# A change to a kernel

A Trainium2 kernel in raw Bass. Each change is traced through the code before it is run; then its result is given, and at the end why.

## The inputs

From the reference program:

~~~python
kernel_name = 'mk_adj_resnorm_d1_adj_512_d124f0'
_drawn_inputs = setup_inputs
def setup_inputs(seed: int = 0):
    np.random.seed(seed)
    _w = jnp.asarray
    def _rec_inputs():
        import jax
        import jax.numpy as jnp
        _gk = jax.random.key(seed)
        x = -0.0005963 + 1.001 * jax.random.normal(jax.random.fold_in(_gk, 1), (3327, 512), jnp.float32)
        _w = (1.0 + jnp.arange(3327, dtype=jnp.float32)) ** -0.5
        _w = _w / _w.mean()
        _pij = jnp.clip(0.00480914 * _w[:, None] * _w[None, :], 0.0, 1.0)
        _a = jax.random.uniform(jax.random.fold_in(_gk, 2), (3327, 3327)) < _pij
        _af = _a.astype(jnp.float32)
        adj = _af
        return x, adj
    x, adj = _rec_inputs()
    def _L0_gnn_setup():
        import jax, jax.numpy as jnp
        import numpy as np
        N = 6144
        D_IN = 512
        D_OUT = 512
        DENSITY = 0.005
        key = jax.random.key(seed)
        ks = jax.random.split(key, 12)
        x = jax.random.normal(ks[0], (N, D_IN), dtype=jnp.float32)
        adj_a = (jax.random.uniform(ks[1], (N, N)) < DENSITY).astype(jnp.float32)
        adj_b = (jax.random.uniform(ks[2], (N, N)) < DENSITY).astype(jnp.float32)
        W_sa = jax.random.normal(ks[3], (D_IN, D_OUT), dtype=jnp.float32) * (1.414 / np.sqrt(D_IN + D_OUT))
        a_sa = jax.random.normal(ks[4], (1, 2 * D_OUT), dtype=jnp.float32) * (1.414 / np.sqrt(1 + 2 * D_OUT))
        stdv = 1.0 / np.sqrt(D_OUT)
        W_gcnb = jax.random.uniform(ks[5], (D_IN, D_OUT), minval=-stdv, maxval=stdv, dtype=jnp.float32)
        b_gcnb = jax.random.uniform(ks[6], (D_OUT,), minval=-stdv, maxval=stdv, dtype=jnp.float32)
        s = 1.0 / np.sqrt(2 * D_IN)
        Wa = jax.random.uniform(ks[7], (1, 2 * D_IN), minval=-s, maxval=s, dtype=jnp.float32)
        ba = jax.random.uniform(ks[8], (1,), minval=-s, maxval=s, dtype=jnp.float32)
        Wb = jax.random.uniform(ks[9], (1, 2 * D_IN), minval=-s, maxval=s, dtype=jnp.float32)
        bb = jax.random.uniform(ks[10], (1,), minval=-s, maxval=s, dtype=jnp.float32)
        return {'x': x, 'adj_a': adj_a, 'adj_b': adj_b, 'W_sa': W_sa, 'a_sa': a_sa, 'W_gcnb': W_gcnb, 'b_gcnb': b_gcnb, 'Wa': Wa, 'ba': ba, 'Wb': Wb, 'bb': bb}
    _L0_gnn_all = _L0_gnn_setup()
    _L0_gnn_in = {k: v for k, v in _L0_gnn_all.items() if k in ('W_sa', 'a_sa', 'W_gcnb', 'b_gcnb', 'Wa', 'ba', 'Wb', 'bb', )}
    del _L0_gnn_all
    return {
        "x": x,
        "adj": adj,
        "L0_gnn_W_sa": _L0_gnn_in["W_sa"],
        "L0_gnn_a_sa": _L0_gnn_in["a_sa"],
        "L0_gnn_W_gcnb": _L0_gnn_in["W_gcnb"],
        "L0_gnn_b_gcnb": _L0_gnn_in["b_gcnb"],
        "L0_gnn_Wa": _L0_gnn_in["Wa"],
        "L0_gnn_ba": _L0_gnn_in["ba"],
        "L0_gnn_Wb": _L0_gnn_in["Wb"],
        "L0_gnn_bb": _L0_gnn_in["bb"],
    }
def setup_inputs(seed=0):
    import zlib
    import numpy as np
    out = dict(_drawn_inputs(seed))
    spreads = {}
    factors = {'L0_gnn_a_sa': 3.283, 'L0_gnn_b_gcnb': 21.63, 'L0_gnn_Wa': 3.196}
    for name, (base, spread) in spreads.items():
        noise = np.random.default_rng([zlib.crc32(name.encode()), seed]).standard_normal(out[name].shape)
        drawn = base * np.exp(spread * noise) if base else spread * noise
        out[name] = jnp.asarray(drawn.astype(out[name].dtype))
    for name, factor in factors.items():
        out[name] = (out[name] * factor).astype(out[name].dtype)
    return out
~~~

## The kernel

This version passes the check below. Parts that the changes do not touch are left out, as marked.

~~~python
from contextlib import ExitStack
import concourse.bass as bass
from concourse import mybir
ALU = mybir.AluOpType
ACT = mybir.ActivationFunctionType
AX_X = mybir.AxisListType.X
F32 = mybir.dt.float32
F32R = mybir.dt.float32r
BF16 = mybir.dt.bfloat16
P = 128
SLOPE = 0.01
EPS_ATTN = 1e-5
EPS_NORM = 1e-5
RING = 3
E_RING = 2
STAGES = 4
def chunks_of(tiles):
# ... lines 18 to 30 stand in the diff
            return ctx.enter_context(nc.sbuf_tensor(name, shape, dt))
        def psum(name, shape):
            return ctx.enter_context(nc.psum_tensor(name, shape, F32))
        def sem(name):
            return ctx.enter_context(nc.semaphore(name))
        x_hi = sb("x_hi", [P, TILES, D], F32R)
        x_lo = sb("x_lo", [P, TILES, D], F32R)
        w_hi = sb("w_hi", [P, 2, KT, D], F32R)
        w_lo = sb("w_lo", [P, 2, KT, D], F32R)
        width = [CHUNKS[s][1] for s in range(RING)]
        adj = [sb(f"adj{s}", [P, width[s], P]) for s in range(RING)]
        adj_r = [sb(f"adj_r{s}", [P, width[s], P], F32R) for s in range(RING)]
        e_hi = [sb(f"e_hi{s}", [P, width[s], P], F32R) for s in range(RING)]
        e_lo = [sb(f"e_lo{s}", [P, width[s], P], F32R) for s in range(RING)]
        e_raw = [sb(f"e_raw{s}", [P, max(width), P]) for s in range(E_RING)]
        esum = sb("esum", [P, 2, NC, P])
        zt_hi = sb("zt_hi", [P, 2, D], F32R)
        zt_lo = sb("zt_lo", [P, 2, D], F32R)
        work = sb("work", [P, STAGES, D])
        stage = [work[:, n, :] for n in range(STAGES)]
# ... lines 51 to 60 stand in the diff
        ones = sb("ones", [P, P])
        diag = sb("diag", [P, P])
# ... lines 63 to 75 stand in the diff
        factor = sb("factor", [P, 8])
        scratch = sb("scratch", [P, 16])
        norm = sb("norm", [P, 2, 2])
        z1 = [psum(f"z1_{n}", [P, D]) for n in range(2)]
        z2 = [psum(f"z2_{n}", [P, D]) for n in range(2)]
        zt = [psum(f"zt_{n}", [P, D]) for n in range(2)]
        proj = psum("proj", [P, D])
        misc = psum("misc", [P, D])
        l_psum = misc[:, 0:P]
        den_psum = misc[:, P:P + 1]
        staged = [sem(f"staged{n}") for n in range(STAGES)]
        vectors = sem("vectors")
        a_loaded = sem("a_loaded")
        bias_loaded = sem("bias_loaded")
        adj_loaded = [sem(f"adj_loaded{s}") for s in range(RING)]
# ... lines 91 to 97 stand in the diff
        cols_held = sem("cols_held")
        row_joined, row_dots, diag_ready = sem("row_joined"), sem("row_dots"), sem("diag_ready")
# ... lines 100 to 107 stand in the diff
        y_steps, stats_ready = sem("y_steps"), sem("stats_ready")
        factor_ready, moment_steps, norm_ready, y_ready = (sem(n) for n in ("factor_ready", "moment_steps",
                                                                            "norm_ready", "y_ready"))
        block = ctx.enter_context(nc.Block())
# ... lines 112 to 125 stand in the diff
            return isinstance(t, int) and t == LAST
        def has_older(t):
            return not isinstance(t, int) or t >= 2
        def x_rows(t):
            if isinstance(t, int):
                return x_hi[:, t, :].bitcast(F32), x_lo[:, t, :].bitcast(F32)
            return tuple(v[:, bass.ds(t, 1), :].rearrange("p o d -> p (o d)").bitcast(F32) for v in (x_hi, x_lo))
        @block.sync
# ... lines 134 to 182 stand in the diff
                sp.wait_ge(stored[n], 16 * TILES // 2)
        @block.gpsimd
        def _(pool):
            nc.gpsimd.memset(ident[:, :], 0.0).then_inc(ident_zero, 1)
            pool.wait_ge(ident_zero, 1)
            nc.gpsimd.affine_select(out=ident[:, :], in_=ident[:, :], compare_op=ALU.not_equal, fill=1.0, base=0,
                                    pattern=[[-1, P]], channel_multiplier=1).then_inc(ident_ready, 1)
            nc.gpsimd.memset(ones[:, :], 1.0).then_inc(ones_ready, 1)
            for n, value in enumerate((0.5, 1.0 / D, 0.25, EPS_NORM, -0.5, 1.5, 1.0)):
# ... lines 192 to 198 stand in the diff
                                        ALU.subtract).then_inc(w_lo_ready, 1)
            for m in range(2):
                for k in range(KT):
                    split_w(k, m)
            def moments(t, parity):
                s, m = stats[:, parity, :], scratch
                pool.wait_ge(stats_ready, t + 1)
                steps = [
                    (m[:, 0:2], s[:, 1:3], s[:, 4:6], ALU.add),
                    (m[:, 2:3], s[:, 1:2], s[:, 4:5], ALU.subtract),
                    (m[:, 3:4], m[:, 2:3], m[:, 2:3], ALU.mult),
                    (m[:, 4:6], m[:, 0:2], factor[:, 0:2], ALU.mult),
                    (m[:, 6:7], m[:, 3:4], factor[:, 2:3], ALU.mult),
                    (m[:, 7:8], m[:, 5:6], m[:, 6:7], ALU.add),
                    (m[:, 8:9], m[:, 7:8], factor[:, 3:4], ALU.add),
                    (m[:, 9:10], m[:, 8:9], factor[:, 4:5], ALU.pow),
                    (m[:, 10:11], m[:, 9:10], m[:, 9:10], ALU.mult),
                    (m[:, 11:12], m[:, 10:11], m[:, 8:9], ALU.mult),
                    (m[:, 12:13], m[:, 11:12], factor[:, 4:5], ALU.mult),
                    (m[:, 13:14], m[:, 12:13], factor[:, 5:6], ALU.add),
                    (norm[:, parity, 1:2], m[:, 13:14], m[:, 9:10], ALU.mult),
                    (norm[:, parity, 0:1], m[:, 4:5], factor[:, 6:7], ALU.mult),
                ]
                for n, (dst, a, b, op) in enumerate(steps):
                    if n:
                        pool.wait_ge(moment_steps, t * (len(steps) - 1) + n)
# ... lines 225 to 238 stand in the diff
                j, n = CHUNKS[c]
                e = e_raw[c % E_RING]
# ... lines 241 to 247 stand in the diff
                                                bias=r_col[:, j + k:j + k + 1])
                ins.then_inc(relu_done, 1)
                act.wait_ge(relu_done, t * NC + (c + 1))
                for k in range(n):
                    ins = nc.scalar.activation(e[:, k, :], e[:, k, :], ACT.Exp, scale=SLOPE - 1.0,
# ... lines 253 to 261 stand in the diff
                for g in range(2):
                    nc.scalar.activation(denom[:, parity, g:g + 1], gate_z[:, g:g + 1], ACT.Exp, scale=-1.0,
# ... lines 264 to 331 stand in the diff
                since(pe, denoms, t)
                for c in range(NC):
# ... lines 334 to 403 stand in the diff
                    nc.vector.tensor_tensor(x_lo[:, jt, :], stage[item % STAGES], x_hi[:, jt, :].bitcast(F32),
# ... lines 405 to 411 stand in the diff
                dve.wait_ge(row_joined, t + 1)
                dot(x_row[:, :], v_l[:, :], 1.0, 0.0, row_cols[:, parity, 2:3], row_dots, t * 3)
                for g in range(2):
                    dot(x_row[:, :], w_gate[:, g, 1, :], -1.0, gate_bias[:, g:g + 1], row_cols[:, parity, g:g + 1],
                        row_dots, t * 3 + (g + 1))
                since(dve, l_spread, t)
                dve.wait_ge(row_dots, t * 3 + 3)
                nc.vector.tensor_scalar(diag[:, :], ident[:, :], row_cols[:, parity, 2:3], None, ALU.mult) \
                    .then_inc(diag_ready, 1)
            def hold_cols(t, parity):
                nc.vector.tensor_copy(held_cols[:, :], row_cols[:, parity, :]).then_inc(cols_held, 1)
            def l_copy(t, parity):
                dve.wait_ge(l_spread, t + 1)
                nc.vector.tensor_copy(l_row[:, parity, :], l_psum).then_inc(l_ready, 1)
            def parts(t, parity, c):
                n = CHUNKS[c][1]
                s = c % RING
# ... lines 429 to 439 stand in the diff
                    .then_inc(e_lo_ready, 1)
                if c == 0:
                    since(dve, den_ready, t - 1)
# ... lines 443 to 483 stand in the diff
                dve.wait_ge(tanh_ready, t + 1)
                nc.vector.scalar_tensor_tensor(y[parity], y[parity], 0.5, lo, ALU.mult, ALU.add).then_inc(y_steps, 1)
                dve.wait_ge(y_steps, t * 2 + 1)
                nc.vector.scalar_tensor_tensor(y[parity], y[parity], 0.5, hi, ALU.add, ALU.add).then_inc(y_steps, 1)
                dve.wait_ge(y_steps, t * 2 + 2)
                nc.vector.bn_stats(stats[:, parity, :], y[parity]).then_inc(stats_ready, 1)
            def normalise(t, parity):
# ... lines 491 to 509 stand in the diff
                        if has_older(t):
                            add_bias(t - 2, parity)
# ... lines 512 to 536 stand in the diff
def kernel(x, adj, L0_gnn_W_sa, L0_gnn_a_sa, L0_gnn_W_gcnb, L0_gnn_b_gcnb, L0_gnn_Wa, L0_gnn_ba, L0_gnn_Wb,
           L0_gnn_bb):
    import numpy as np
    import concourse.bacc as bacc
    from concourse.bass_utils import run_bass_kernel_spmd
    x = np.asarray(x)
    adj = np.asarray(adj)
    nodes, d = x.shape
    tiles = -(-nodes // P)
    x_pad = np.zeros((tiles * P, d), x.dtype)
    x_pad[:nodes] = x
    adj_pad = np.zeros((tiles * P, tiles * P), adj.dtype)
    adj_pad[:nodes, :nodes] = adj
    adj_t = adj_pad.reshape(tiles, P, tiles, P).transpose(0, 3, 2, 1)
    arrays = {
# ... lines 552 to 558 stand in the diff
        "ba": np.asarray(L0_gnn_ba).reshape(1, 1),
        "wb": np.asarray(L0_gnn_Wb),
        "bb": np.asarray(L0_gnn_bb).reshape(1, 1),
    }
    arrays = {f"{name}_dram": np.ascontiguousarray(a) for name, a in arrays.items()}
# ... lines 564 to 566 left out
    out = nc.dram_tensor("out_dram", (tiles, P, d), F32, kind="ExternalOutput").ap()
    adj_resnorm_kernel(nc, *args, out)
    r = run_bass_kernel_spmd(nc, [arrays], core_ids=[0])
    return np.asarray(r.results[0]["out_dram"]).reshape(tiles * P, d)[:nodes]
~~~

## The check

Each version is built for the chip and then run in the instruction-level simulator with its race detector on. The run must end, and the outputs must be finite and agree with the reference within bounds. A version can fail by a data race, a semaphore race, a deadlock, NaN or inf, wrong values, a read of memory that it has not written, or a refusal by the build. The simulator fills memory that was never written with NaN and refuses most reads of bytes that still belong to an earlier tile. The race detector takes semaphore waits and drains, with what follows from them, as order. Queue order serves between TensorE's matmuls and transposes, except in the row-tile case below; on another engine it does not order a compute instruction's write after an earlier compute instruction's read, whatever the distance. It also counts as data races, when nothing orders them, two engines on one PSUM bank and 32-partition quadrant, reads included; two matmuls from different row tiles of one tiling mode into one bank and quadrant; and two Pool instructions in which different Q7 cores both read or both write the same 16 partitions, the cores being counted from each operand's start partition. A wait on an engine's compute instruction covers its earlier compute instructions. Most reads of SBUF or PSUM bytes last written under another tensor's name are refused, padding included.

## Change 1, to the kernel above

~~~diff
--- before.py
+++ after.py
@@ -18,13 +18,19 @@
     sizes = [5, 4, 4, 5, 4, 4]
     assert sum(sizes) == tiles and len(sizes) % RING == 0 and len(sizes) % E_RING == 0
     return [(sum(sizes[:c]), n) for c, n in enumerate(sizes)]
-def adj_resnorm_kernel(nc, x, adj_t, w_sa, a_sa, w_gcnb, b_gcnb, wa, ba, wb, bb, out):
+def groups_of(tiles):
+    sizes = [3] * 8 + [2]
+    assert sum(sizes) == tiles and 2 * len(sizes) % RING == 0
+    return [(sum(sizes[:g]), n) for g, n in enumerate(sizes)]
+def adj_resnorm_kernel(nc, x, adj_t, w_sa, w_sa_t, a_sa, w_gcnb, b_gcnb, wa, ba, wb, bb, out):
     TILES, _, D = x.shape
     KT = D // P
     CHUNKS = chunks_of(TILES)
     NC = len(CHUNKS)
+    GROUPS = groups_of(TILES)
+    EARLY = 2 * len(GROUPS)
     LAST = TILES - 1
-    NST = KT + TILES + KT
+    STAGED_X, STAGED_W = KT, KT + TILES
     assert TILES % 2 == 0
     with ExitStack() as ctx:
         def sb(name, shape, dt=F32):
@@ -51,10 +57,10 @@
         zs = work[:, 0:2, :]
         y = [work[:, 2, :], work[:, 3, :]]
         x_row = sb("x_row", [P, D])
+        work_a = x_row[:, :].rearrange("p (k m) -> p k m", k=KT)
         product = sb("product", [P, D], BF16)
-        a_row = [x_row[:, :], sb("a_right", [P, D])[:, :]]
         v_l = sb("v_l", [P, D])
-        v_r = a_row[1]
+        v_r = sb("v_r", [P, D])[:, :]
         w_gate = sb("w_gate", [P, 2, 2, D])
         bias_row = v_r
         ident = sb("ident", [P, P])
@@ -63,13 +69,14 @@
         l_row = sb("l_row", [P, 2, P])
         r_col = sb("r_col", [P, TILES])
         r_neg = sb("r_neg", [P, TILES])
-        v_col = sb("v_col", [P, 2, KT])
+        a_col = sb("a_col", [P, 2, KT])
         gate_bias = sb("gate_bias", [P, 2])
         row_cols = sb("row_cols", [P, 2, 3])
         held_cols = sb("held_cols", [P, 3])
         gate_z = sb("gate_z", [P, 2])
         denom = sb("denom", [P, 2, 4])
-        inverse = sb("inverse", [P, 2, 4])
+        gates = sb("gates", [P, 2, 2])
+        inverse = sb("inverse", [P, 2])
         row_w = sb("row_w", [P, 2])
         alpha = sb("alpha", [P, 2])
         stats = sb("stats", [P, 2, 6])
@@ -91,7 +98,7 @@
         stored = [sem(f"stored{n}") for n in range(2)]
         ident_zero, ident_ready = sem("ident_zero"), sem("ident_ready")
         ones_ready = sem("ones_ready")
-        v_dots, v_spread, v_ready = sem("v_dots"), sem("v_spread"), sem("v_ready")
+        a_spread, v_summed, v_ready = sem("a_spread"), sem("v_summed"), sem("v_ready")
         w_hi_ready, w_lo_ready = sem("w_hi_ready"), sem("w_lo_ready")
         x_hi_ready, r_dot, r_ready, x_lo_ready = sem("x_hi_ready"), sem("r_dot"), sem("r_ready"), sem("x_lo_ready")
         bias_neg = sem("bias_neg")
@@ -100,8 +107,9 @@
         l_spread, l_ready = sem("l_spread"), sem("l_ready")
         relu_done, exp_done, adj_r_ready = sem("relu_done"), sem("exp_done"), sem("adj_r_ready")
         masked, e_hi_ready, e_lo_ready, esum_ready = sem("masked"), sem("e_hi_ready"), sem("e_lo_ready"), sem("esum_ready")
-        chunk_used, den_ready = sem("chunk_used"), sem("den_ready")
+        adj_r_used, parts_used, den_ready = sem("adj_r_used"), sem("parts_used"), sem("den_ready")
         z_dots, gate_exp = sem("z_dots"), sem("gate_exp")
+        gate_denoms, gates_ready = sem("gate_denoms"), sem("gates_ready")
         denoms, inverses, alpha_ready, zs_ready = sem("denoms"), sem("inverses"), sem("alpha_ready"), sem("zs_ready")
         zt_ready, zt_hi_ready, zt_lo_ready = sem("zt_ready"), sem("zt_hi_ready"), sem("zt_lo_ready")
         proj_ready, u_ready, tanh_ready = sem("proj_ready"), sem("u_ready"), sem("tanh_ready")
@@ -112,14 +120,21 @@
         def since(eng, s, value):
             if not isinstance(value, int) or value > 0:
                 eng.wait_ge(s, value)
-        def for_tiles(eng, tile):
-            tile(0, 0)
-            tile(1, 1)
+        def for_tiles(eng, tile, start=0):
+            for t in range(start, 2):
+                tile(t, t)
             with eng.Fori(1, TILES // 2 - 1) as pair:
                 tile(pair * 2, 0)
                 tile(pair * 2 + 1, 1)
             tile(LAST - 1, 0)
-            tile(LAST, 1)
+        def piece(t, c):
+            return t * NC + (EARLY + c + (NC if last(t) else 0))
+        def copied(t, c):
+            return t * NC + (EARLY - 2 * NC + c)
+        def adj_landed(eng, base, c):
+            eng.wait_ge(adj_loaded[c % RING], base + (c // RING + 1) * 16)
+        def loads_before(t, again=True):
+            return t * (NC // RING * 16) + (EARLY // RING + (NC // RING if last(t) and again else 0)) * 16
         def first(t):
             return isinstance(t, int) and t == 0
         def last(t):
@@ -134,49 +149,69 @@
         def _(sp):
             def load_stage(n):
                 before = n - STAGES
-                if 0 <= before < KT:
-                    sp.wait_ge(v_dots, 2 * (before + 1))
-                    sp.wait_ge(w_lo_ready, before + 1)
-                elif before >= KT:
-                    sp.wait_ge(x_lo_ready, before - KT + 1)
-                if n < KT:
-                    rows = w_sa[n]
-                elif n < KT + TILES:
-                    rows = x[n - KT]
+                if 0 <= before < STAGED_X:
+                    sp.wait_ge(v_summed, KT + before + 1)
+                elif STAGED_X <= before < STAGED_W:
+                    sp.wait_ge(x_lo_ready, before - STAGED_X + 1)
+                elif before >= STAGED_W:
+                    sp.wait_ge(w_lo_ready, before - STAGED_W + 1)
+                if n < STAGED_X:
+                    rows = w_sa_t[n]
+                elif n < STAGED_W:
+                    rows = x[n - STAGED_X]
                 else:
-                    rows = w_gcnb[n - KT - TILES]
+                    rows = (w_sa, w_gcnb)[(n - STAGED_W) // KT][(n - STAGED_W) % KT]
                 sp.dma_start(stage[n % STAGES], rows).then_inc(staged[n % STAGES], 16)
-            def load_adj(t, c):
+            def load_early(g, t):
+                j, n = GROUPS[g]
+                number = 2 * g + t
+                since(sp, adj_r_ready, number - RING + 1)
+                sp.dma_start(adj[number % RING][:, 0:n, :], adj_t[t, :, j:j + n, :]) \
+                    .then_inc(adj_loaded[number % RING], 16)
+            def load_adj(t, c, copies, masks):
                 j, n = CHUNKS[c]
-                since(sp, masked, t * NC + (c - RING + 1))
-                since(sp, adj_r_ready, t * NC + (c - RING + 1))
+                since(sp, adj_r_ready, copies)
+                since(sp, masked, masks)
                 sp.dma_start(adj[c % RING][:, :, :], adj_t[t, :, j:j + n, :]).then_inc(adj_loaded[c % RING], 16)
             def store(t, parity):
                 sp.wait_ge(y_ready, t + 1)
                 sp.dma_start(out[t], y[parity]).then_inc(stored[parity], 16)
+            sp.dma_start(a_col[:, :, :], a_sa).then_inc(a_loaded, 16)
             for n in range(KT):
                 load_stage(n)
-            for n in range(2):
-                sp.dma_start(a_row[n], a_sa[:, n * D:(n + 1) * D].to_broadcast([P, D])).then_inc(a_loaded, 16)
+            load_early(0, 0)
+            load_early(0, 1)
             for n, w in enumerate((wa, wb)):
                 sp.dma_start(w_gate[:, n, :, :].rearrange("p h d -> p (h d)"),
                              w.to_broadcast([P, 2 * D])).then_inc(vectors, 16)
             for n, b in enumerate((ba, bb)):
                 sp.dma_start(gate_bias[:, n:n + 1], b.to_broadcast([P, 1])).then_inc(vectors, 16)
+            for g, (j, n) in enumerate(GROUPS):
+                for jt in range(j, j + n):
+                    load_stage(STAGED_X + jt)
+                if g + 1 < len(GROUPS):
+                    for t in range(2):
+                        load_early(g + 1, t)
             def tile(t, parity):
-                for c, (j, n) in enumerate(CHUNKS):
+                for c in range(NC):
+                    if isinstance(t, int) and t < 2:
+                        load_adj(t, c, EARLY, t * NC + (c - RING + 1))
+                    else:
+                        load_adj(t, c, 0, t * NC + (c - RING + 1))
                     if first(t):
-                        for jt in range(j, j + n):
-                            load_stage(KT + jt)
-                    load_adj(t, c)
+                        for w in range(2 * KT * c // NC, 2 * KT * (c + 1) // NC):
+                            load_stage(STAGED_W + w)
                 if first(t):
-                    for k in range(KT):
-                        load_stage(KT + TILES + k)
                     sp.wait_ge(x_lo_ready, TILES)
                     sp.dma_start(bias_row, b_gcnb.to_broadcast([P, D])).then_inc(bias_loaded, 16)
                 if has_older(t):
                     store(t - 2, parity)
             for_tiles(sp, tile)
+            for c in range(NC):
+                load_adj(LAST, c, copied(LAST, c) - (RING - 1), LAST * NC + min(c - RING + 1, 0))
+            for c in range(NC):
+                load_adj(LAST, c, copied(LAST, NC), LAST * NC + (c - RING + 1))
+            store(LAST - 2, 1)
             store(LAST - 1, 0)
             store(LAST, 1)
             for n in range(2):
@@ -192,7 +227,7 @@
                 nc.gpsimd.memset(factor[:, n:n + 1], value).then_inc(factor_ready, 1)
             pool.wait_ge(factor_ready, 7)
             def split_w(k, m):
-                n = k if m == 0 else KT + TILES + k
+                n = STAGED_W + m * KT + k
                 pool.wait_ge(staged[n % STAGES], 16 * (n // STAGES + 1))
                 pool.wait_ge(w_hi_ready, m * KT + k + 1)
                 nc.gpsimd.tensor_tensor(w_lo[:, m, k, :], stage[n % STAGES], w_hi[:, m, k, :].bitcast(F32),
@@ -225,14 +260,15 @@
                     ins = nc.gpsimd.tensor_tensor(dst, a, b, op)
                     ins.then_inc(moment_steps if n < len(steps) - 1 else norm_ready, 1)
             for_tiles(pool, moments)
+            moments(LAST, 1)
         @block.scalar
         def _(act):
             def w_part(k, m):
-                n = k if m == 0 else KT + TILES + k
+                n = STAGED_W + m * KT + k
                 act.wait_ge(staged[n % STAGES], 16 * (n // STAGES + 1))
                 nc.scalar.copy(w_hi[:, m, k, :], stage[n % STAGES]).then_inc(w_hi_ready, 1)
             def x_part(jt):
-                n = KT + jt
+                n = STAGED_X + jt
                 act.wait_ge(staged[n % STAGES], 16 * (n // STAGES + 1))
                 nc.scalar.copy(x_hi[:, jt, :], stage[n % STAGES]).then_inc(x_hi_ready, 1)
             def weights(t, parity, c):
@@ -241,7 +277,7 @@
                 if c == 0:
                     act.wait_ge(l_ready, t + 1)
                 if first(t):
-                    act.wait_ge(r_ready, 2 * (c + 1))
+                    act.wait_ge(r_ready, j + n)
                 since(act, esum_ready, t * NC + (c - E_RING + 1))
                 for k in range(n):
                     ins = nc.scalar.activation(e[:, k, :], l_row[:, parity, :], ACT.Relu,
@@ -253,9 +289,15 @@
                                                 bias=r_neg[:, j + k:j + k + 1])
                 ins.then_inc(exp_done, 1)
             def adjacency(t, c):
-                act.wait_ge(adj_loaded[c % RING], (t * (NC // RING) + (c // RING + 1)) * 16)
-                since(act, chunk_used, t * NC + (c - RING + 1))
+                adj_landed(act, loads_before(t, again=False), c)
+                act.wait_ge(adj_r_used, copied(t, c) - (RING - 1))
                 nc.scalar.copy(adj_r[c % RING][:, :, :], adj[c % RING][:, :, :]).then_inc(adj_r_ready, 1)
+            def adjacency_early(g, t):
+                n, number = GROUPS[g][1], 2 * g + t
+                act.wait_ge(adj_loaded[number % RING], (number // RING + 1) * 16)
+                since(act, adj_r_used, number - RING + 1)
+                nc.scalar.copy(adj_r[number % RING][:, 0:n, :], adj[number % RING][:, 0:n, :]) \
+                    .then_inc(adj_r_ready, 1)
             def gate_exps(t, parity):
                 act.wait_ge(z_dots, t * 2 + 2)
                 act.wait_ge(cols_held, t + 1)
@@ -264,68 +306,101 @@
                                          bias=held_cols[:, g:g + 1])
                 nc.scalar.activation(row_w[:, parity:parity + 1], held_cols[:, 2:3], ACT.Exp,
                                      scale=-SLOPE).then_inc(gate_exp, 1)
-            def zt_part(t):
-                act.wait_ge(zt_ready, t + 1)
-                since(act, proj_ready, t)
-                for h in range(2):
-                    ins = nc.scalar.copy(zt_hi[:, h, :], zt[h][:, :])
-                ins.then_inc(zt_hi_ready, 1)
+            def zt_part(t, h):
+                act.wait_ge(zt_ready, t * 2 + (2 - h))
+                since(act, proj_ready, t * 2 - h)
+                nc.scalar.copy(zt_hi[:, h, :], zt[h][:, :]).then_inc(zt_hi_ready, 1)
             def tanh_half(t, parity):
                 act.wait_ge(u_ready, t + 1)
                 nc.scalar.activation(y[parity], y[parity], ACT.Tanh, scale=0.5).then_inc(tanh_ready, 1)
-            for k in range(KT):
-                w_part(k, 0)
+            act.wait_ge(v_summed, KT)
+            nc.scalar.copy(v_r, zt[1][:, :]).then_inc(v_ready, 1)
+            for g, (j, n) in enumerate(GROUPS):
+                for jt in range(j, j + n):
+                    x_part(jt)
+                for t in range(2):
+                    adjacency_early(g, t)
+                if g == 1:
+                    act.wait_ge(v_summed, 2 * KT)
+                    nc.scalar.copy(v_l[:, :], zt[0][:, :]).then_inc(v_ready, 1)
+                if g == 7:
+                    weights(0, 0, 0)
+                    weights(0, 0, 1)
             def tile(t, parity):
-                for c, (j, n) in enumerate(CHUNKS):
+                for c in range(NC):
+                    if not (first(t) and c < 2):
+                        weights(t, parity, c)
+                    if has_older(t):
+                        adjacency(t, c)
                     if first(t):
-                        for jt in range(j, j + n):
-                            x_part(jt)
-                    weights(t, parity, c)
-                    adjacency(t, c)
+                        for w in range(2 * KT * c // NC, 2 * KT * (c + 1) // NC):
+                            w_part(w % KT, w // KT)
                     if c == 3 and not first(t):
                         gate_exps(t - 1, 1 - parity)
                         if has_older(t):
                             tanh_half(t - 2, parity)
                     if c == 5 and not first(t):
-                        zt_part(t - 1)
-                if first(t):
-                    for k in range(KT):
-                        w_part(k, 1)
+                        zt_part(t - 1, 1)
+                        zt_part(t - 1, 0)
             for_tiles(act, tile)
+            for c in range(NC):
+                adjacency(LAST, c)
+                if c < 2:
+                    weights(LAST, 1, c)
+                if c == 2:
+                    gate_exps(LAST - 1, 0)
+                    tanh_half(LAST - 2, 1)
+            zt_part(LAST - 1, 1)
+            zt_part(LAST - 1, 0)
+            weights(LAST, 1, 2)
+            weights(LAST, 1, 3)
             gate_exps(LAST, 1)
+            weights(LAST, 1, 4)
             tanh_half(LAST - 1, 0)
-            zt_part(LAST)
+            weights(LAST, 1, 5)
+            zt_part(LAST, 1)
+            zt_part(LAST, 0)
             tanh_half(LAST, 1)
         @block.tensor
         def _(pe):
-            def spread_v():
-                pe.wait_ge(ones_ready, 1)
-                for h in range(2):
-                    for k in range(KT):
-                        pe.wait_ge(diag_ready, h * KT + k + 1)
-                        nc.tensor.matmul(zt[h][:, k * P:(k + 1) * P], ones[:, :], diag[:, :], start=True,
-                                         stop=True).then_inc(v_spread, 1)
+            def sum_v(h):
+                for k in range(KT):
+                    pe.wait_ge(a_spread, (1 - h) * KT + k + 1)
+                    pe.wait_ge(staged[k], 16)
+                    nc.tensor.matmul(zt[h][:, :], work_a[:, k, :], stage[k], start=(k == 0),
+                                     stop=(k == KT - 1)).then_inc(v_summed, 1)
             def spread_l(t):
-                pe.wait_ge(diag_ready, t + (2 * KT + 1))
+                pe.wait_ge(diag_ready, t + 1)
                 nc.tensor.matmul(l_psum, ones[:, :], diag[:, :], start=True, stop=True).then_inc(l_spread, 1)
-            def chunk(t, parity, c):
+            def sum_z2(buffer, parity, j, n):
+                for k in range(n):
+                    jt = j + k
+                    nc.tensor.matmul(z2[parity][:, :], buffer[:, k, :], x_hi[:, jt, :], start=(jt == 0), stop=False)
+                    ins = nc.tensor.matmul(z2[parity][:, :], buffer[:, k, :], x_lo[:, jt, :], start=False,
+                                           stop=(jt == TILES - 1))
+                ins.then_inc(adj_r_used, 1)
+            def early(g, t):
+                j, n = GROUPS[g]
+                number = 2 * g + t
+                pe.wait_ge(adj_r_ready, number + 1)
+                pe.wait_ge(x_lo_ready, j + n)
+                sum_z2(adj_r[number % RING], t, j, n)
+            def chunk_z2(t, parity, c):
+                pe.wait_ge(adj_r_ready, copied(t, c) + 1)
+                if c == 0:
+                    pe.wait_ge(zs_ready, t * 2 - 2)
+                sum_z2(adj_r[c % RING], parity, *CHUNKS[c])
+            def chunk_z1(t, parity, c):
                 j, n = CHUNKS[c]
                 s = c % RING
-                pe.wait_ge(adj_r_ready, t * NC + (c + 1))
                 pe.wait_ge(e_lo_ready, t * NC + (c + 1))
-                if first(t):
-                    pe.wait_ge(x_lo_ready, j + n)
-                if c == 0:
-                    since(pe, zs_ready, t - 1)
                 for k in range(n):
                     jt = j + k
-                    begin, end = jt == 0, jt == TILES - 1
-                    nc.tensor.matmul(z2[parity][:, :], adj_r[s][:, k, :], x_hi[:, jt, :], start=begin, stop=False)
-                    nc.tensor.matmul(z2[parity][:, :], adj_r[s][:, k, :], x_lo[:, jt, :], start=False, stop=end)
-                    nc.tensor.matmul(z1[parity][:, :], e_hi[s][:, k, :], x_hi[:, jt, :], start=begin, stop=False)
+                    nc.tensor.matmul(z1[parity][:, :], e_hi[s][:, k, :], x_hi[:, jt, :], start=(jt == 0), stop=False)
                     nc.tensor.matmul(z1[parity][:, :], e_hi[s][:, k, :], x_lo[:, jt, :], start=False, stop=False)
-                    ins = nc.tensor.matmul(z1[parity][:, :], e_lo[s][:, k, :], x_hi[:, jt, :], start=False, stop=end)
-                ins.then_inc(chunk_used, 1)
+                    ins = nc.tensor.matmul(z1[parity][:, :], e_lo[s][:, k, :], x_hi[:, jt, :], start=False,
+                                           stop=(jt == TILES - 1))
+                ins.then_inc(parts_used, 1)
             def denominator(t, parity):
                 pe.wait_ge(esum_ready, t * NC + NC)
                 pe.wait_ge(l_ready, TILES if last(t) else t + 2)
@@ -334,70 +409,85 @@
                     ins = nc.tensor.matmul(den_psum, esum[:, parity, c, :], ones[:, 0:1], start=(c == 0),
                                             stop=(c == NC - 1))
                 ins.then_inc(den_ready, 1)
-            def turn(t):
-                pe.wait_ge(zs_ready, t + 1)
-                since(pe, zt_lo_ready, t)
-                for h in range(2):
-                    for k in range(KT):
-                        ins = nc.tensor.transpose(zt[h][:, k * P:(k + 1) * P], zs[:, h, k * P:(k + 1) * P],
-                                                   ident[:, :])
+            def turn(t, h):
+                pe.wait_ge(zs_ready, t * 2 + (2 - h))
+                since(pe, zt_lo_ready, t * 2 - h)
+                for k in range(KT):
+                    ins = nc.tensor.transpose(zt[h][:, k * P:(k + 1) * P], zs[:, h, k * P:(k + 1) * P], ident[:, :])
                 ins.then_inc(zt_ready, 1)
-            def project(t):
-                pe.wait_ge(zt_lo_ready, t + 1)
-                if first(t):
-                    pe.wait_ge(w_lo_ready, 2 * KT)
-                since(pe, u_ready, t)
-                steps = [(h, k, a, b) for h in range(2) for k in range(KT)
-                         for a, b in ((zt_hi, w_hi), (zt_hi, w_lo), (zt_lo, w_hi))]
-                for n, (h, k, a, b) in enumerate(steps):
-                    ins = nc.tensor.matmul(proj[:, :], a[:, h, k * P:(k + 1) * P], b[:, h, k, :], start=(n == 0),
-                                            stop=(n == len(steps) - 1))
+            def project(t, h):
+                pe.wait_ge(zt_lo_ready, t * 2 + (2 - h))
+                if h == 1:
+                    if first(t):
+                        pe.wait_ge(w_lo_ready, 2 * KT)
+                    since(pe, u_ready, t)
+                for k in range(KT):
+                    for a, b in ((zt_hi, w_hi), (zt_hi, w_lo), (zt_lo, w_hi)):
+                        ins = nc.tensor.matmul(proj[:, :], a[:, h, k * P:(k + 1) * P], b[:, h, k, :],
+                                               start=(h == 1 and k == 0 and a is zt_hi and b is w_hi),
+                                               stop=(h == 0 and k == KT - 1 and a is zt_lo))
                 ins.then_inc(proj_ready, 1)
-            spread_v()
-            spread_l(0)
+            sum_v(1)
+            sum_v(0)
+            for g in range(len(GROUPS)):
+                for t in range(2):
+                    early(g, t)
+                if g == 6:
+                    spread_l(0)
             def tile(t, parity):
                 for c in range(NC):
-                    chunk(t, parity, c)
-                    if c == 0 and not last(t):
+                    if has_older(t):
+                        chunk_z2(t, parity, c)
+                    chunk_z1(t, parity, c)
+                    if c == 0:
                         since(pe, denoms, t - 1)
                         spread_l(t + 1)
                     if c == 2 and not first(t):
-                        turn(t - 1)
+                        turn(t - 1, 1)
+                        turn(t - 1, 0)
                     if c == 4 and not first(t):
-                        project(t - 1)
+                        project(t - 1, 1)
+                        project(t - 1, 0)
                 denominator(t, parity)
             for_tiles(pe, tile)
-            turn(LAST)
-            project(LAST)
+            for c in range(NC):
+                chunk_z2(LAST, 1, c)
+                if c == 2:
+                    turn(LAST - 1, 1)
+                    turn(LAST - 1, 0)
+            chunk_z1(LAST, 1, 0)
+            project(LAST - 1, 1)
+            project(LAST - 1, 0)
+            for c in range(1, NC):
+                chunk_z1(LAST, 1, c)
+                if c == 4:
+                    turn(LAST, 1)
+            denominator(LAST, 1)
+            project(LAST, 1)
+            turn(LAST, 0)
+            project(LAST, 0)
         @block.vector
         def _(dve):
             def dot(in0, in1, scale, start, accum, done, count):
                 since(dve, done, count)
                 nc.vector.tensor_tensor_reduce(product[:, :], in0, in1, scale, start, ALU.mult, ALU.add,
                                                accum).then_inc(done, 1)
-            dve.wait_ge(a_loaded, 32)
-            for k in range(KT):
-                dve.wait_ge(staged[k], 16)
-                for h in range(2):
-                    dot(stage[k], a_row[h], 1.0, 0.0, v_col[:, h, k:k + 1], v_dots, 2 * k + h)
-            dve.wait_ge(ident_ready, 1)
-            dve.wait_ge(v_dots, 2 * KT)
-            for h in range(2):
+            dve.wait_ge(a_loaded, 16)
+            dve.wait_ge(ones_ready, 1)
+            for h in (1, 0):
+                if h == 0:
+                    dve.wait_ge(v_summed, KT)
                 for k in range(KT):
-                    since(dve, v_spread, h * KT + k)
-                    nc.vector.tensor_scalar(diag[:, :], ident[:, :], v_col[:, h, k:k + 1], None, ALU.mult) \
-                        .then_inc(diag_ready, 1)
-            dve.wait_ge(v_spread, 2 * KT)
-            nc.vector.tensor_copy(v_l[:, :], zt[0][:, :]).then_inc(v_ready, 1)
-            nc.vector.tensor_copy(v_r, zt[1][:, :]).then_inc(v_ready, 1)
+                    nc.vector.tensor_scalar(work_a[:, k, :], ones[:, :], a_col[:, h, k:k + 1], None, ALU.mult) \
+                        .then_inc(a_spread, 1)
             dve.wait_ge(vectors, 16 * 4)
             nc.vector.tensor_scalar(gate_bias[:, :], gate_bias[:, :], -1.0, None, ALU.mult).then_inc(bias_neg, 1)
-            dve.wait_ge(v_ready, 2)
             dve.wait_ge(bias_neg, 1)
-            def sources(c):
-                j, n = CHUNKS[c]
+            dve.wait_ge(v_ready, 1)
+            def sources(g):
+                j, n = GROUPS[g]
                 for jt in range(j, j + n):
-                    item = KT + jt
+                    item = STAGED_X + jt
                     dve.wait_ge(staged[item % STAGES], 16 * (item // STAGES + 1))
                     dot(stage[item % STAGES], v_r, 1.0, 0.0, r_col[:, jt:jt + 1], r_dot, jt)
                     dve.wait_ge(x_hi_ready, jt + 1)
@@ -405,7 +495,7 @@
                                             ALU.subtract).then_inc(x_lo_ready, 1)
                 dve.wait_ge(r_dot, j + n)
                 nc.vector.tensor_scalar(r_neg[:, j:j + n], r_col[:, j:j + n], -SLOPE, None, ALU.mult) \
-                    .then_inc(r_ready, 2)
+                    .then_inc(r_ready, n)
             def target(t, parity):
                 hi, lo = x_rows(t)
                 nc.vector.tensor_tensor(x_row[:, :], hi, lo, ALU.add).then_inc(row_joined, 1)
@@ -429,11 +519,13 @@
                 e = e_raw[c % E_RING][:, 0:n, :]
                 count = t * NC + (c + 1)
                 dve.wait_ge(exp_done, count)
-                dve.wait_ge(adj_loaded[s], (t * (NC // RING) + (c // RING + 1)) * 16)
+                adj_landed(dve, loads_before(t), c)
+                if has_older(t) and not last(t):
+                    dve.wait_ge(adj_r_ready, copied(t, c) + 1)
                 nc.vector.scalar_tensor_tensor(e, adj[s][:, :, :], 0.0, e, ALU.not_equal, ALU.mult) \
                     .then_inc(masked, 1)
                 dve.wait_ge(masked, count)
-                since(dve, chunk_used, t * NC + (c - RING + 1))
+                since(dve, parts_used, t * NC + (c - RING + 1))
                 nc.vector.tensor_copy(e_hi[s][:, :, :], e).then_inc(e_hi_ready, 1)
                 dve.wait_ge(e_hi_ready, count)
                 nc.vector.tensor_tensor(e_lo[s][:, :, :], e, e_hi[s][:, :, :].bitcast(F32), ALU.subtract) \
@@ -443,41 +535,48 @@
                 nc.vector.tensor_reduce(esum[:, parity, c, :], e.rearrange("p j i -> p i j"), AX_X, ALU.add) \
                     .then_inc(esum_ready, 1)
             def gate_dots(t, parity):
-                dve.wait_ge(chunk_used, t * NC + NC)
+                if last(t):
+                    dve.wait_ge(adj_r_used, copied(LAST, NC))
+                else:
+                    dve.wait_ge(parts_used, t * NC + NC)
                 for g in range(2):
                     dot(z2[parity][:, :], w_gate[:, g, 0, :], 1.0, 0.0, gate_z[:, g:g + 1], z_dots, t * 2 + g)
-            def scale_sums(t, parity):
+            def scale_z2(t, parity):
                 dve.wait_ge(gate_exp, t + 1)
-                nc.vector.tensor_scalar(denom[:, parity, 0:2], denom[:, parity, 0:2], 1.0, None, ALU.add)
+                nc.vector.tensor_scalar(denom[:, parity, 0:2], denom[:, parity, 0:2], 1.0, None, ALU.add) \
+                    .then_inc(gate_denoms, 1)
+                dve.wait_ge(gate_denoms, t + 1)
+                nc.vector.reciprocal(gates[:, parity, :], denom[:, parity, 0:2]).then_inc(gates_ready, 1)
+                dve.wait_ge(gates_ready, t + 1)
+                if first(t):
+                    dve.wait_ge(w_lo_ready, 2 * KT)
+                    dve.wait_ge(bias_loaded, 16)
+                since(dve, zt_ready, t * 2)
+                nc.vector.tensor_scalar(zs[:, 1, :], z2[parity][:, :], gates[:, parity, 1:2], None, ALU.mult) \
+                    .then_inc(zs_ready, 1)
+            def scale_z1(t, parity):
                 dve.wait_ge(den_ready, t + 1)
                 nc.vector.tensor_scalar(denom[:, parity, 2:3], den_psum, row_w[:, parity:parity + 1], EPS_ATTN,
                                         ALU.mult, ALU.add).then_inc(denoms, 1)
                 dve.wait_ge(denoms, t + 1)
-                nc.vector.reciprocal(inverse[:, parity, 0:3], denom[:, parity, 0:3]).then_inc(inverses, 1)
+                nc.vector.reciprocal(inverse[:, parity:parity + 1], denom[:, parity, 2:3]).then_inc(inverses, 1)
                 dve.wait_ge(inverses, t + 1)
-                nc.vector.scalar_tensor_tensor(alpha[:, parity:parity + 1], inverse[:, parity, 0:1],
-                                               row_w[:, parity:parity + 1], inverse[:, parity, 2:3], ALU.mult,
+                nc.vector.scalar_tensor_tensor(alpha[:, parity:parity + 1], gates[:, parity, 0:1],
+                                               row_w[:, parity:parity + 1], inverse[:, parity:parity + 1], ALU.mult,
                                                ALU.mult).then_inc(alpha_ready, 1)
-                if first(t):
-                    dve.wait_ge(w_lo_ready, 2 * KT)
-                    dve.wait_ge(bias_loaded, 16)
-                since(dve, zt_ready, t)
-                nc.vector.tensor_scalar(zs[:, 1, :], z2[parity][:, :], inverse[:, parity, 1:2], None, ALU.mult)
                 dve.wait_ge(alpha_ready, t + 1)
                 nc.vector.tensor_scalar(zs[:, 0, :], z1[parity][:, :], alpha[:, parity:parity + 1], None, ALU.mult) \
                     .then_inc(zs_ready, 1)
-            def zt_rest(t):
-                dve.wait_ge(zt_hi_ready, t + 1)
-                since(dve, proj_ready, t)
-                for h in range(2):
-                    ins = nc.vector.tensor_tensor(zt_lo[:, h, :], zt[h][:, :], zt_hi[:, h, :].bitcast(F32),
-                                                   ALU.subtract)
-                ins.then_inc(zt_lo_ready, 1)
+            def zt_rest(t, h):
+                dve.wait_ge(zt_hi_ready, t * 2 + (2 - h))
+                since(dve, proj_ready, t * 2 - h)
+                nc.vector.tensor_tensor(zt_lo[:, h, :], zt[h][:, :], zt_hi[:, h, :].bitcast(F32),
+                                        ALU.subtract).then_inc(zt_lo_ready, 1)
             def add_bias(t, parity):
-                dve.wait_ge(proj_ready, t + 1)
+                dve.wait_ge(proj_ready, t * 2 + 2)
                 if has_older(t):
                     dve.wait_ge(stored[parity], (t - parity) * 8)
-                nc.vector.scalar_tensor_tensor(y[parity], bias_row, inverse[:, parity, 1:2], proj[:, :],
+                nc.vector.scalar_tensor_tensor(y[parity], bias_row, gates[:, parity, 1:2], proj[:, :],
                                                ALU.mult, ALU.add).then_inc(u_ready, 1)
             def residual(t, parity):
                 hi, lo = x_rows(t)
@@ -491,19 +590,20 @@
                 dve.wait_ge(norm_ready, t + 1)
                 nc.vector.tensor_scalar(y[parity], y[parity], norm[:, parity, 0:1], norm[:, parity, 1:2],
                                         ALU.subtract, ALU.mult).then_inc(y_ready, 1)
+            for g in range(len(GROUPS)):
+                sources(g)
+                if g == 2:
+                    dve.wait_ge(v_ready, 2)
+                    dve.wait_ge(x_lo_ready, GROUPS[0][1])
+                    target(0, 0)
+                if g == 7:
+                    l_copy(0, 0)
             def tile(t, parity):
                 for c in range(NC):
-                    if first(t):
-                        sources(c)
-                        if c == 0:
-                            dve.wait_ge(x_lo_ready, CHUNKS[0][1])
-                            target(0, 0)
-                            l_copy(0, 0)
                     parts(t, parity, c)
-                    if c == 0 and not first(t):
-                        hold_cols(t - 1, 1 - parity)
-                    if c == 0 and not last(t):
+                    if c == 0:
                         if not first(t):
+                            hold_cols(t - 1, 1 - parity)
                             dve.wait_ge(cols_held, t)
                         target(t + 1, 1 - parity)
                     if c == 2:
@@ -512,25 +612,43 @@
                         if not first(t):
                             gate_dots(t - 1, 1 - parity)
                     if c == 3:
-                        if not last(t):
-                            l_copy(t + 1, 1 - parity)
+                        l_copy(t + 1, 1 - parity)
                         if not first(t):
-                            scale_sums(t - 1, 1 - parity)
+                            scale_z2(t - 1, 1 - parity)
+                            scale_z1(t - 1, 1 - parity)
                     if c == 4 and has_older(t):
                         residual(t - 2, parity)
                     if c == 5:
                         if not first(t):
-                            zt_rest(t - 1)
+                            zt_rest(t - 1, 1)
+                            zt_rest(t - 1, 0)
                         if has_older(t):
                             normalise(t - 2, parity)
             for_tiles(dve, tile)
+            add_bias(LAST - 2, 1)
+            hold_cols(LAST - 1, 0)
+            gate_dots(LAST - 1, 0)
+            scale_z2(LAST - 1, 0)
+            scale_z1(LAST - 1, 0)
+            dve.wait_ge(gate_exp, LAST)
+            hold_cols(LAST, 1)
+            residual(LAST - 2, 1)
+            zt_rest(LAST - 1, 1)
+            zt_rest(LAST - 1, 0)
+            for c in range(3):
+                parts(LAST, 1, c)
+            normalise(LAST - 2, 1)
+            parts(LAST, 1, 3)
+            gate_dots(LAST, 1)
+            parts(LAST, 1, 4)
+            scale_z2(LAST, 1)
             add_bias(LAST - 1, 0)
-            hold_cols(LAST, 1)
-            gate_dots(LAST, 1)
-            scale_sums(LAST, 1)
+            parts(LAST, 1, 5)
             residual(LAST - 1, 0)
-            zt_rest(LAST)
+            zt_rest(LAST, 1)
             normalise(LAST - 1, 0)
+            scale_z1(LAST, 1)
+            zt_rest(LAST, 0)
             add_bias(LAST, 1)
             residual(LAST, 1)
             normalise(LAST, 1)
@@ -552,7 +670,8 @@
         "x": x_pad.reshape(tiles, P, d),
         "adj_t": adj_t,
         "w_sa": np.asarray(L0_gnn_W_sa).reshape(d // P, P, d),
-        "a_sa": np.asarray(L0_gnn_a_sa),
+        "w_sa_t": np.asarray(L0_gnn_W_sa).T.reshape(d // P, P, d),
+        "a_sa": np.asarray(L0_gnn_a_sa).reshape(2, d // P, P).transpose(2, 0, 1),
         "w_gcnb": np.asarray(L0_gnn_W_gcnb).reshape(d // P, P, d),
         "b_gcnb": np.asarray(L0_gnn_b_gcnb).reshape(1, d),
         "wa": np.asarray(L0_gnn_Wa),
~~~

### Trace

1. Hunks in the diff's order:
 - Helpers: `groups_of` gives eight groups of 3 and one of 2. TILES=26, KT=4, NC=6, EARLY=18, LAST=25, STAGED_X=4, STAGED_W=30.
 - Memory: `work_a` is a view of `x_row`; `v_r`, `a_col`, `gates` and a smaller `inverse`.
 - Semaphores: `a_spread`, `v_summed`, `adj_r_used`, `parts_used`, `gate_denoms` and `gates_ready` are new; `v_dots`, `v_spread` and `chunk_used` go.
 - `for_tiles` stops at tile 24; count helpers are added; the SP load order changes, with tile 25's adjacency loaded twice.
 - Pool: `split_w` numbering and a separate `moments(LAST, 1)`.
 - ACT: early adjacency copies, `v_r`/`v_l` copies, `zt_part` by half, a written-out tail.
 - PE: `sum_v`, early z2 for tiles 0 and 1, z2 and z1 split, turn and project by half, a tail.
 - DVE: `work_a` spreading, sources by group, scaling split in two, a tail.
 - Host: `w_sa_t` and a transposed `a_sa`.

2. Are the new operands well formed? `a_sa` becomes [128,2,4], matching `a_col`, with element [p,h,k] = a[h*512+k*128+p]. Row p of `w_sa_t[k]` is output column k*128+p of W. `sum_v` contracts over p and accumulates over k, so every partition of `zt[h]` receives v. Both operands are F32, 128 by 128 and 128 by 512, filling one 2 KiB bank. The argument-list lines are left out; the dictionary order matches the new signature. SBUF growth is nil apart from padding: `v_r` replaces `a_right`, `a_col` replaces `v_col`, and `gates` plus `inverse` take 24 bytes where `inverse` took 32.

3. `dve.wait_ge(ident_ready, 1)` and PE's wait on `ones_ready` are removed. Does DVE's `diag` product read `ident` unordered? DVE waits `ones_ready`, whose memset follows the `affine_select` on Pool, and a wait on an engine's compute instruction covers its earlier compute instructions. PE inherits both through `a_spread`. Closed.

4. `work_a` is written for h=1 and then h=0. The second writing waits `v_summed` 4, after all h=1 matmuls. `sum_v` wants `a_spread` 1..4, then 5..8. `load_stage(4)` waits `v_summed` 5, the last reader of slot 0; `load_stage(7)` waits 8. PE's `staged[k] >= 16` cannot meet the next load, which follows its matmul. ACT reads `zt[1]` after 4 while PE fills `zt[0]`, another bank. `target(0,0)` overwrites `x_row` only after `v_ready` 2, which follows `v_summed` 8. `turn(0,0)` writes `zt[0]` after a DVE scaling that waited on ACT's `gate_exp`, later than the `v_l` copy.

5. Early loads: number = 2g+t runs 0..17 over three slots. Number 3 waits `adj_r_ready` 1, and 17 waits 15: each is the copy of number-3. ACT and PE use `adj_r_used` by the same arithmetic. Each slot gets 6 loads, so base 96 for tile 0 is right. `copied(2,0)=18`, `copied(24,5)=155`, `copied(25,0)=156`, `copied(25,6)=162`, and 18+23*6+6=162. Tile 0 chunk 0 waits slot value 112, the seventh load.

6. Tiles 2..24 pass copies=0 to `load_adj`. Can a DMA overwrite `adj` before ACT copies it? DVE waits `adj_r_ready` `copied(t,c)+1` before masking, and SP waits for that mask: at (2,3), `masked` 13 is chunk (2,0). Closed. Tile 25 skips that wait, but its masks use a second load. First pass: c=0 waits 154 copies and 148 masks, where mask 148 is chunk (24,3); c=3 waits 157 copies. Second pass waits all 162 copies, with `masked` 151..153 for c=3..5. Slot values are 896 before tile 25 and 928 before its second pass, as `loads_before` returns.

7. Stage slots: the w order is m then k on SP, ACT and Pool. Tile 0's ranges, 8c//6 to 8(c+1)//6, cover 0..7 once. Load 30 waits `x_lo_ready` 23; load 34 waits `w_lo_ready` 1. Slot 2 reaches 128 at load 30, as awaited. The first zs write waits `w_lo_ready` 8 and `bias_loaded`; the bias DMA over `v_r` waits `x_lo_ready` 26, covering every dot.

8. Does ACT's `weights(0,0,0)` at g=7 deadlock? It needs `l_ready` 1, given by DVE after `sources(7)`; that needs `l_spread` 1 after PE's `early(6,1)`, whose copies ACT has issued, and `target(0,0)` from g=2. `r_ready` grows by n, reaching 6 for the wait of 5 and 9 for the wait of 9. No cycle.

9. Half-tile counts: h=1 comes first, so `zs_ready`, `zt_ready`, `zt_hi_ready`, `zt_lo_ready` and `proj_ready` reach 2t+1 and then 2t+2. The reuse waits 2t-h name the previous tile's same half. `chunk_z2` at c=0 waits `zs_ready` 2t-2, so both z2 and z1 of tile t-2 are free; at t=25 this is 48. z1's write follows on the same PE queue, and the Trainium skill's TensorE page says matmuls start and complete in program order. The start flag of `proj` falls on h=1, k=0, hi by hi; stop falls in h=0. A transpose between the halves goes to another bank.

10. Same-engine rewrites on DVE: `gates[parity]` was last read by `add_bias(t-2)`. `residual(t-2)` waits `tanh_ready`, which follows `u_ready`, before `scale_z2(t)`. `inverse` is covered by `alpha_ready`, `alpha` by `zt_ready`, denom column 2 by `inverses`. `product` reuse closes on `r_dot`, `row_dots`, `z_dots` or `gate_exp`. The misc bank: `l_copy` precedes the denominator by `l_ready` t+2, and `spread_l` waits for the denoms of two tiles earlier. As the Trainium skill's PSUM page warns, safety goes by bank; the remaining reads are in banks PE is not writing.

11. Tail, traced for a cycle. ACT copies chunks 0..2 and issues weights 0 and 1 and `gate_exps(24)`, awaiting `z_dots` 50 and `cols_held` 25, which DVE supplies first. PE stops at `turn(24,1)` after z2 chunk 2; DVE gives `zs_ready` 49 and 50. ACT's copies of chunks 3..5 need `adj_r_used` 157..159, already reached. `zt_part` and `zt_rest` of 24 follow, then parts 0..2, then `chunk_z1(25,0)` releases parts 3. `gate_dots(25)` waits 162 and comes before parts 4, while ACT does `gate_exps(25)` before weights 4. `add_bias(24)` precedes parts 5, and ACT's tanh of 24 precedes weights 5. `turn(25,1)` wants `zs_ready` 51 from `scale_z2(25)`. Then the denominator, `project(25,1)` and `turn(25,0)` at 52 follow `scale_z1(25)`. `add_bias(25)` wants `stored[1]` 192, twelve stores up to tile 23; that store waits only on masks to 153. No cycle.

12. Pool and stores: `moments(LAST,1)` restores the dropped tile; stores 23, 24 and 25 bring each parity to 13, which is 208. `l_copy` totals 26, meeting the last denominator.

13. Weighing: no fault was found. The riskiest access is tile 25's second load into `adj` over buffers ACT still copies; `load_adj(LAST, c, copied(LAST, NC), ...)` closes it. Next is DVE's `ident` read, closed by `ones_ready`. The remaining risk is a slip in the long tail. The forecast is a pass.

Verdict before the run: it passes the check (chance of passing: 86 in 100).

### Result

The version passed the check.

## Why change 1 passed

A near version deadlocked:

~~~text
DeadlockException: Deadlock detected!
simulate(): machine quiescent with 50 timeline(s) still parked — deadlock:
  core 0 I-1373: parked on SemWait { wait: SyncWait { sync_type: semaphore, id: 137, ant_name: Some("esum_ready"), wait_mode: sem_ge_imm, wait_value: Some(151), wait_reg: None }, receive_overhead_ns: 8 }
  core 0 I-2549: parked on SemWait { wait: SyncWait { sync_type: semaphore, id: 133, ant_name: Some("adj_r_ready"), wait_mode: sem_ge_imm, wait_value: Some(160), wait_reg: None }, receive_overhead_ns: 29 }
[cut]
~~~

From that version to this one (the hunks that bear on the fault; 5 others are left out):

~~~diff
--- before.py
+++ after.py
@@ -346,11 +346,12 @@
             for c in range(NC):
                 adjacency(LAST, c)
-                if c < 3:
+                if c < 2:
                     weights(LAST, 1, c)
-                if c == 3:
+                if c == 2:
                     gate_exps(LAST - 1, 0)
                     tanh_half(LAST - 2, 1)
             zt_part(LAST - 1, 1)
             zt_part(LAST - 1, 0)
+            weights(LAST, 1, 2)
             weights(LAST, 1, 3)
             gate_exps(LAST, 1)
@@ -623,6 +626,4 @@
                             normalise(t - 2, parity)
             for_tiles(dve, tile)
-            for c in range(3):
-                parts(LAST, 1, c)
             add_bias(LAST - 2, 1)
             hold_cols(LAST - 1, 0)
@@ -635,4 +636,6 @@
             zt_rest(LAST - 1, 1)
             zt_rest(LAST - 1, 0)
+            for c in range(3):
+                parts(LAST, 1, c)
             normalise(LAST - 2, 1)
             parts(LAST, 1, 3)
~~~

The written-out tail for tile 25 could most easily have locked up. Masking that tile needs a second load, since `parts(LAST, 1, 0)` waits 928 + 16 = 944 on its slot. That load waits `copied(LAST, NC)` = 162 adjacency copies. So ACT must reach its last copy without needing anything that DVE does from those parts onward.

The near version broke this. `weights(LAST, 1, 2)` waits `esum_ready` 150 + (2 - 2 + 1) = 151, the printed wait, and stood before `adjacency(LAST, 3)`. Value 151 comes from `parts(LAST, 1, 0)`, which needs the second load and so copy 162, issued behind that wait. The other printed wait, `adj_r_ready` 160, fits `chunk_z2(LAST, 1, 3)`: 159 + 1.

Here `if c < 2:` keeps `weights(LAST, 1, 2)` behind all six copies. Weights 0 and 1 need from DVE only `esum_ready` 149 and 150 and `l_ready` 26, all given in its tile 24. The DVE move is needed too: `gate_exps(LAST - 1, 0)` at `c == 2` waits for DVE's `hold_cols` and `gate_dots`, which now precede `parts(LAST, 1, 0)`. Either edit alone would leave a cycle by the code (not run). The rule, that an in-order stream must not wait on work needing its own later instruction, follows from the code and the message.

On a chip. No chip run of this version is shown, and a pass in the simulator leaves that open.

The trace in hindsight. Step 11 decided it: its walk of the tail puts gate exps 24, copies 3 to 5 and parts 0 to 2 in an order that can run. It never states the wait that failed nearby, `esum_ready` 151 for `weights(LAST, 1, 2)`; with step 6's "Second pass waits all 162 copies" that link was within reach.

Step 11 is false in "that store waits only on masks to 153". `store(LAST - 2, 1)` waits `y_ready` 24, and stands on SP behind the second-pass loads, which wait 162 copies as well as masks to 153. No cycle follows, since `normalise(LAST - 2, 1)`, and parts 0 to 2 before it, precede `add_bias(LAST, 1)`.

Step 11 is also false, as worded, in "Then the denominator, `project(25,1)` and `turn(25,0)` at 52 follow `scale_z1(25)`". `scale_z1(LAST, 1)` waits `den_ready` 26, which `denominator(LAST, 1)` gives, and `project(LAST, 1)` waits `zt_lo_ready` 51 from `zt_rest(LAST, 1)`, which stands before `scale_z1(LAST, 1)` on DVE. Of the three only `turn(LAST, 0)` waits for `scale_z1(LAST, 1)`.

Step 2 rested the argument order on left-out lines; the pass settles that.

To carry over. When a loop's last trip is written out by hand and a buffer is loaded a second time, list what the second load waits for, and check that the engine supplying it issues all of it before any wait fed by that load.
